# A change to a kernel

A Trainium2 kernel in raw Bass. Each change is traced through the code before it is run; then its result is given, and at the end why.

## The inputs

The reference program's inputs, by name, type and shape:

~~~text
x: float32 [8, 512, 256]
condB_zX: float32 [8]
condB_zY: float32 [8]
condB_zR: float32 [8]
itok_B_0_2: int32 [8]
L0_ffn_router_weight: float32 [256, 8]
L0_ffn_gate_up_proj: float32 [8, 256, 512]
L0_ffn_gate_up_proj_bias: float32 [8, 512]
L0_ffn_down_proj: float32 [8, 256, 256]
L0_ffn_down_proj_bias: float32 [8, 256]
L1_cond_W1: float32 [256, 64]
L1_cond_b1: float32 [64]
L1_cond_v: float32 [64]
L1_ffn_kernel: bfloat16 [256, 256]
L1_ffn_input_scale: float32 [1]
L1_ffn_kernel_scale: float32 [1]
L1_ffn_bias: bfloat16 [256]
~~~

## The kernel

This version passes the check below. Parts that the changes do not touch are left out, as marked.

~~~python
from contextlib import ExitStack
import concourse.bass as bass
from concourse import mybir
ALU = mybir.AluOpType
ACT = mybir.ActivationFunctionType
AX = mybir.AxisListType
F32 = mybir.dt.float32
F32R = mybir.dt.float32r
BF16 = mybir.dt.bfloat16
I32 = mybir.dt.int32
U32 = mybir.dt.uint32
P = 128
ALPHA, LIMIT = 1.702, 7.0
NEG = -1.0e30
EXPONENT_BITS = 0x7F800000
FP8_LEAST_NORMAL = 2.0 ** -6
FP8_GRID = 1.5 * 2.0 ** 20
# ... lines 18 to 32 left out
def ds(i, n=1):
    return bass.ds(i, n)
def wait_count(eng, semaphore, count):
    if not isinstance(count, int) or count > 0:
        eng.wait_ge(semaphore, count)
# ... lines 38 to 50 left out
def adaln_ffn_kernel(nc, x, zx, zy, zr, kinds, router_w, gate_up_w, gate_up_b, down_w, down_b,
                     w1, b1, v, ffn_k, in_scale, k_scale, ffn_b, out):
    B, S, H = x.shape
    E = router_w.shape[1]
    I = down_w.shape[1]
    A = w1.shape[1]
    F = ffn_k.shape[1]
    GU = 2 * I
    TB = S // P
    NT = B * TB
    KH, KI = H // P, I // P
    assert B == E and H == I == F == 256 and TB == 4 and B % 2 == 0
    UNROLL = 8
    MOST = (2 * B * S - E) // P + E
# ... lines 65 to 78 left out
    with ExitStack() as ctx:
        def sem(name):
            return ctx.enter_context(nc.semaphore(name))
        def memory(scope):
            return lambda name, shape, dt=F32: scope.enter_context(nc.sbuf_tensor(name, shape, dt))
        bank = [ctx.enter_context(nc.psum_tensor(f"bank{i}", [P, 512], F32)) for i in range(8)]
        sb = memory(ctx)
        X = sb("X", [P, NT, H])
        tok_w = sb("tok_w", [P, 2, NT])
        ident = sb("ident", [P, P])
        with ExitStack() as ab:
            sb = memory(ab)
            gu_hi = sb("gu_hi", [P, E, KH, GU], F32R)
# ... lines 92 to 100 stand in the diff
            with ExitStack() as a:
                sb = memory(a)
                x_hi = sb("x_hi", [P, 2, TB, H], F32R)
                x_lo = sb("x_lo", [P, 2, TB, H], F32R)
# ... lines 105 to 109 left out
                raw_gb = sb("raw_gb", [P, E * GU // P])
                raw_db = sb("raw_db", [P, E * H // P])
                flat_gb = sb("flat_gb", [P, 2, E * GU // P], F32R)
                flat_db = sb("flat_db", [P, 2, E * H // P], F32R)
# ... lines 114 to 118 left out
                router_sb = sb("router_sb", [P, KH, E])
                logits = sb("logits", [P, TB, E])
# ... lines 121 to 124 left out
                expert_f = sb("expert_f", [P, E])
                raw_row, NE = raw_gu[:].rearrange("p s k f -> p (s k f)"), E * NT
                part = lambda i, n: raw_row[:, i * NE:(i + n) * NE]
                pick = part(0, 2).rearrange("p (c e t) -> p c e t", c=2, e=E)
                follow, totals, upto = (part(i, 1).rearrange("p (e t) -> p e t", e=E) for i in (2, 3, 4))
                picked = part(5, 1).bitcast(BF16)[:, 0:NE].rearrange("p (e t) -> p e t", e=E)
                pair_no = raw_row[:, 6 * NE:6 * NE + 4 * NB].rearrange("p (v n) -> p v n", v=4)
                ends = sb("ends", [P, 6, E])
                ends_i = sb("ends_i", [P, 2, E], I32)
                slot_i = sb("slot_i", [P, 3, 2, NT], I32)
                slot_q = sb("slot_q", [P, 2, NT], BF16)
                slot_b = sb("slot_b", [P, 2, NT], BF16)
                column_i = sb("column_i", [P, P], I32)
# ... lines 138 to 146 left out
                row_i = sb("row_i", [P, 1], I32)
# ... lines 148 to 150 left out
                blk_i = sb("blk_i", [1, NB], I32)
                blk_f = sb("blk_f", [1, NB])
                blk_past = uT[0:1].rearrange("p k s -> p (k s)")[:, 0:NB * E].rearrange("p (n e) -> p n e", e=E)
                blk_e = sb("blk_e", [1, NB])
            with ExitStack() as b_:
# ... lines 156 to 159 left out
                gate = sb("gate", [P, 2, I])
                up = sb("up", [P, 2, I])
                tanh = sb("tanh", [P, 2, I])
                glu = sb("glu", [P, 2, I])
                act = sb("act", [P, 2, I])
# ... lines 165 to 167 left out
        sb = memory(ctx)
        X_hi = sb("X_hi", [P, NT, H + 2], F32R)
        X_lo = sb("X_lo", [P, NT, H + 2], F32R)
        kind_row = sb("kind_row", [1, 4, B])
        kind_row_i = sb("kind_row_i", [1, 2, B], I32)
# ... lines 173 to 178 left out
        counts = sb("counts", [P, 3, TB])
        counts_i = sb("counts_i", [P, TB], I32)
        ones_f = sb("ones_f", [P, P])
        row_no = sb("row_no", [P, 2], I32)
        col_no = sb("col_no", [P, 2, R], I32)
# ... lines 184 to 197 left out
        score_lhs = sb("score_lhs", [P, P], F32R)
        reach_lhs = sb("reach_lhs", [P, QS, R], F32R)
        max_rhs = sb("max_rhs", [P, P], F32R)
# ... lines 201 to 205 left out
        ident_b = sb("ident_b", [P, P], BF16)
        k_raw = sb("k_raw", [P, KH, F], BF16)
        k_quant = sb("k_quant", [P, KH, F], BF16)
        scales = sb("scales", [P, 5])
        bias_f = sb("bias_f", [P, F], BF16)
        decay_lhs = sb("decay_lhs", [P, R, QS, R], F32R)
        with ExitStack() as c1:
            sb = memory(c1)
            picks = sb("picks", [P, 2, 2, TB, H])
            xT_hi = sb("xT_hi", [P, 2, KH, S], F32R)
            xT_lo = sb("xT_lo", [P, 2, KH, S], F32R)
            hidden = sb("hidden", [A, 2, S])
            k_scaled = sb("k_scaled", [P, KH, F])
# ... lines 219 to 237 stand in the diff
            result = sb("result", [P, 2, TB, H])
        pool_const = sem("pool_const")
        diff_step = sem("diff_step")
        z_loaded = sem("z_loaded")
        router_loaded = sem("router_loaded")
        z_step = sem("z_step")
# ... lines 244 to 259 left out
        index_step = sem("index_step")
        top_ready = sem("top_ready")
        hi_ready = sem("hi_ready")
        gu_used = sem("gu_used")
# ... lines 264 to 269 stand in the diff
        ranks_ready = sem("ranks_ready")
        gap_ready = sem("gap_ready")
        odds_ready = sem("odds_ready")
# ... lines 273 to 325 left out
        falls_psum = sem("falls_psum")
# ... lines 327 to 330 left out
        fall_ready = sem("fall_ready")
        states_ready = sem("states_ready")
        probs_lo_ready = sem("probs_lo_ready")
# ... lines 334 to 339 stand in the diff
        bits_ready = sem("bits_ready")
        grid_ready = sem("grid_ready")
        lifted = sem("lifted")
        quant_ready = sem("quant_ready")
        quantT_psum = sem("quantT_psum")
# ... lines 345 to 353 left out
        logit_bank = bank[6][:, 0:TB * E].rearrange("p (t e) -> p t e", e=E)
        rank_bank = bank[7][:, 0:E * NT].rearrange("p (e t) -> p e t", t=NT)
        total_bank = bank[1][:, 0:E * NT].rearrange("p (e t) -> p e t", t=NT)
        turn_bank = bank[0][:, 0:2 * NB].rearrange("p (v n) -> p v n", v=2)
        W_DMAS, BIAS_DMAS, PLACE_DMAS = 2, 2, 6
# ... lines 359 to 371 stand in the diff
        @block.sync
        def _(sp):
            for i, z in enumerate((zx, zy, zr)):
                sp.dma_start(zs[:, i, :], z.partition_broadcast(P)).then_inc(z_loaded, 16)
            sp.dma_start(router_sb[:], router_w.rearrange("(k p) e -> p k e", p=P)).then_inc(router_loaded, 16)
            sp.dma_start(raw_gb[:], gate_up_b.rearrange("e (a f) -> (e a) f", a=P // E)).then_inc(bias_loaded, 16)
            sp.dma_start(raw_db[:], down_b.rearrange("e (a f) -> (e a) f", a=P // E)).then_inc(bias_loaded, 16)
            def load(n, s, k):
                wait_count(sp, x_hi_ready, n - 1)
                sp.dma_start(X[:, ds(n * TB, TB), 0:H],
                             x_v[ds(n)].rearrange("b p t h -> (b p) t h")).then_inc(x_loaded[s], 16)
                wait_count(sp, gu_used, n - 1)
                sp.dma_start(raw_gu[:, s], gate_up_v[ds(n)].rearrange("e p k f -> (e p) k f")).then_inc(w_loaded[s], 16)
                wait_count(sp, dn_used, n - 1)
# ... lines 386 to 391 stand in the diff
                    sp.dma_start(gu_bias[half:half + 1, two].bitcast(F32).rearrange("r e i -> r (e i)"),
                                 flat_gb[:, half, two * part:(two + 1) * part].bitcast(F32)
                                 ).then_inc(bias_placed, 16)
                sp.dma_start(dn_bias[half:half + 1].bitcast(F32).rearrange("r e i -> r (e i)"),
                             flat_db[:, half, :].bitcast(F32)).then_inc(bias_placed, 16)
            for s in range(UNROLL):
                sp.wait_ge(outs_stored[s], 16 * (NB // UNROLL))
            for dst, src in ((w1_sb[:], w1.rearrange("(k p) a -> p k a", p=P)),
                             (b1_sb[:], b1.rearrange("(a o) -> a o", o=1)),
                             (v_sb[:], v.rearrange("(a o) -> a o", o=1))):
                sp.dma_start(dst, src).then_inc(w1_loaded, 16)
            def load_y(n):
                s = n % 2
                for c, used in enumerate((mix_step, mixed)):
                    wait_count(sp, used, n - 1)
                    sp.dma_start(picks[:, s, c],
                                 y_v[c, ds(n)].rearrange("b p t h -> (b p) t h")).then_inc(y_loaded[c][s], 16)
            for n in range(2):
                load_y(n)
            for dst, src in ((kind_row_i[:, 0, :], kinds.rearrange("(o b) -> o b", o=1)),
# ... lines 412 to 415 left out
                sp.dma_start(dst, src).then_inc(c_loaded, 16)
# ... lines 417 to 419 left out
        def _(pool):
# ... lines 421 to 445 left out
            def step_a(n, s, k):
                xn = X[:, ds(n * TB, TB), :]
                pool.wait_ge(x_hi_ready, n + 1)
                pool.tensor_tensor(x_lo[:, s], xn[:, :, 0:H], x_hi[:, s].bitcast(F32),
                                   ALU.subtract).then_inc(x_lo_ready, 1)
                wait_count(pool, flow_step, 2 * n)
                pool.tensor_tensor(pair[:, :, 1:H - 1], xn[:, :, 0:H - 2], xn[:, :, 2:H],
                                   ALU.add).then_inc(pair_ready, 1)
                pool.tensor_tensor(pair[:, :, 0:H:H - 1], xn[:, :, 1:H - 1:H - 3], xn[:, :, 1:H - 1:H - 3],
                                   ALU.add).then_inc(pair_ready, 1)
                pool.wait_ge(hi_ready, 2 * n + 2)
                pool.tensor_tensor(dn_lo[:, ds(n)].rearrange("p e k h -> p (e k) h"), raw_dn[:, s],
                                   dn_hi[:, ds(n)].bitcast(F32).rearrange("p e k h -> p (e k) h"),
                                   ALU.subtract).then_inc(dn_used, 1)
            steps(pool, B, 2, step_a)
            for g in range(GROUPS):
                pool.wait_ge(is_b_ready, 2 * g + 1)
                wait_count(pool, turned, g - 1)
                pool.tensor_tensor(is_b_of[:, g % 2, :, 1, :], is_b[:, g % 2],
                                   tile_no[:, g * GT:(g + 1) * GT].unsqueeze(2).broadcast_to([P, GT, NB]),
                                   ALU.mult).then_inc(is_b_tile, 1)
# ... lines 467 to 487 left out
            pool.memset(X_hi[:, :, H:H + 2].bitcast(F32), 1.0).then_inc(ends_set, 1)
            pool.memset(X_lo[:, :, H:H + 2].bitcast(F32), 0.0).then_inc(ends_set, 1)
# ... lines 490 to 499 left out
            pool.affine_select(out=ident_b[:], in_=zeros[:], compare_op=ALU.not_equal, fill=1.0, base=0,
                               pattern=[[-1, P]], channel_multiplier=1).then_inc(tables, 1)
            def x_low(n):
                pool.wait_ge(X_hi_ready, n + 1)
                pool.tensor_tensor(X_lo[:, n * TB:(n + 1) * TB, 0:H], X[:, n * TB:(n + 1) * TB, 0:H],
                                   X_hi[:, n * TB:(n + 1) * TB, 0:H].bitcast(F32), ALU.subtract).then_inc(X_lo_ready, 1)
# ... lines 506 to 519 stand in the diff
                if n >= 2:
                    pool.wait_ge(result_stored[s], 16 * (n // 2))
                pool.tensor_tensor(result[:, s], X[:, n * TB:(n + 1) * TB, 0:H], ffn_sum[:],
                                   ALU.add).then_inc(result_ready, 1)
            def store(n):
# ... lines 525 to 542 stand in the diff
        def _(a):
            def step_a(n, s, k):
                after, last = later(n, s, k, 2, B), earlier(n, s, k, 1, 2)
                if after is not None:
# ... lines 547 to 554 left out
            def x_rounded(n, s, k):
                a.wait_ge(x_loaded[s], 16 * (k + 1))
                wait_count(a, lap_ready, 2 * (n - 1))
                a.activation(x_hi[:, s], X[:, ds(n * TB, TB), 0:H], ACT.Copy).then_inc(x_hi_ready, 1)
            def flow_begun(n, s, k):
# ... lines 560 to 562 left out
                a.activation(flow[:, s], X[:, ds(n * TB, TB), 0:H], ACT.Identity, scale=zs[:, ZRN, ds(n)],
                             bias=zs[:, SLOPE, ds(n)]).then_inc(flow_ready, 1)
            def weights_rounded(n, s, k):
                a.wait_ge(w_loaded[s], 16 * W_DMAS * (k + 1))
                a.activation(gu_hi[:, ds(n)].rearrange("p e k (two i) -> p (e k) two i", two=2),
                             raw_gu[:, s].rearrange("p k (i two) -> p k two i", two=2), ACT.Copy).then_inc(hi_ready, 1)
                a.activation(dn_hi[:, ds(n)].rearrange("p e k h -> p (e k) h"), raw_dn[:, s],
                             ACT.Copy).then_inc(hi_ready, 1)
            def keep(n, s, k):
                a.wait_ge(u_ready, n + 1)
                a.dma_start(u_v[ds(n)].rearrange("b p t h -> (b p) t h"), flow[:, s]).then_inc(u_kept[s], 16)
            def transposed(n, s, k):
                wait_count(a, logits_psum, n)
# ... lines 576 to 582 stand in the diff
            keep(B - 1, 1, 0)
            transposed(B - 1, 1, 0)
            a.wait_ge(gap_ready, 1)
            a.activation(odds[:, 1], odds[:, 0], ACT.Exp).then_inc(odds_ready, 1)
            a.wait_ge(slots_ready, 2)
            def rows_rounded(n, s, k):
                d = s % 2
                a.wait_ge(rowT_psum, n + 1)
                a.activation(rowT_hi[:, d], bank[2 + d][:, 0:KH * P].rearrange("p (k n) -> p k n", k=KH),
                             ACT.Copy).then_inc(rowT_hi_ready, 1)
# ... lines 593 to 600 left out
            def activate(n, s, k):
                a.wait_ge(gate_ready, n + 1)
                a.activation(tanh[:, s % 2], gate[:, s % 2], ACT.Tanh, scale=ALPHA).then_inc(tanh_ready, 1)
            def transposed_act(n, s, k):
                a.wait_ge(actT_psum, n + 1)
                a.activation(actT_hi[:, s % 2],
                             bank[4 + s % 2][:, 0:KI * P].rearrange("p (k n) -> p k n", k=KI),
                             ACT.Copy).then_inc(actT_hi_ready, 1)
            def finish_down(n, s, k):
# ... lines 610 to 612 left out
                a.activation(outs[:, s, :], bank[6 + s % 2][:, 0:H], ACT.Copy).then_inc(outs_ready, 1)
# ... lines 614 to 621 left out
            a.activation(w1_hi[:], w1_sb[:], ACT.Copy).then_inc(w1_split, 1)
            def scores_of(n):
                s = n % 2
                a.wait_ge(mixed, n + 1)
                a.activation(X_hi[:, n * TB:(n + 1) * TB, 0:H], X[:, n * TB:(n + 1) * TB, 0:H],
                             ACT.Copy).then_inc(X_hi_ready, 1)
                for half in range(KH):
                    a.wait_ge(xT_psum, 2 * n + half + 1)
                    a.activation(xT_hi[:, s, half], bank[2 * s + half][:], ACT.Copy).then_inc(xT_hi_ready, 1)
# ... lines 631 to 641 left out
            a.activation(score_col[:], score_bank.unsqueeze(1).broadcast_to([P, QS, R]),
                         ACT.Copy).then_inc(score_col_ready, 1)
            a.wait_ge(score_row_psum, 1)
            a.activation(score_row[:], bank[0][:, 0:P], ACT.Copy).then_inc(score_row_ready, 1)
            a.wait_ge(tables, POOL_TABLES)
            a.activation(score_lhs[0:2 * R], bank[0][0:2 * R, 0:P], ACT.Copy).then_inc(hi_set, 1)
# ... lines 648 to 653 left out
            a.activation(reach_lhs[0:2 * R], reach[0:2 * R].unsqueeze(1).broadcast_to([2 * R, QS, R]),
                         ACT.Copy).then_inc(hi_set, 1)
            a.wait_ge(max_ready, 1)
            a.activation(max_rhs[2 * R:P], row_max[2 * R:P], ACT.Copy).then_inc(hi_set, 1)
            def exponents(n):
                s = n % 2
                a.wait_ge(gaps_psum, n + 1)
                wait_count(a, pool_psum, TB * (n - 1))
                a.activation(probs_hi[:, s], bank[0][:], ACT.Exp).then_inc(probs_hi_ready, 1)
                wait_count(a, probs_lo_ready, n)
                a.activation(probs[:], bank[0][:], ACT.Exp).then_inc(probs_ready, 1)
                a.wait_ge(falls_psum, n + 1)
                a.activation(falls[:, s], bank[1][:], ACT.Exp).then_inc(falls_ready, 1)
                wait_count(a, falls_lo_ready, n)
# ... lines 668 to 697 stand in the diff
                if (last := earlier(n, s, k, 2, 2)) is not None:
                    route(*last)
                pe.wait_ge(x_lo_ready, n + 1)
                wait_count(pe, u_ready, n - 1)
                for g in range(2):
                    own = ((FIRST, MIDDLE), (MIDDLE, LAST))[g]
                    both, one, into, source = ((AFTER, BEFORE, 1, 0), (BEFORE, AFTER, 0, 3))[g]
                    pe.matmul(lap[s][g][:], diff[:, both], x_hi[:, s, 1:3, :], start=True, stop=False)
                    for half in (x_hi, x_lo):
                        pe.matmul(lap[s][g][:, into * H:(into + 1) * H], diff[:, one], half[:, s, source, :],
# ... lines 708 to 711 left out
                    mm = pe.matmul(lap[s][g][:], diff[:, both], x_lo[:, s, 1:3, :], start=False, stop=True)
                    mm.then_inc(lap_ready, 1)
                if (last := earlier(n, s, k, 1, 2)) is not None:
                    u_transposed(*last)
            def u_transposed(n, s, k):
                pe.wait_ge(u_ready, n + 1)
                wait_count(pe, uT_ready, 2 * n)
                for half in range(KH):
                    for t in range(TB):
                        mm = pe.transpose(uT_bank[half][:, t * P:(t + 1) * P],
                                          flow[:, s, t, half * P:(half + 1) * P], ident[:])
                    mm.then_inc(uT_psum, 1)
            def route(n, s, k):
                wait_count(pe, logits_ready, n)
                pe.wait_ge(uT_ready, 2 * n + 2)
                for t in range(TB):
                    for half in range(KH):
                        mm = pe.matmul(logit_bank[:, t, :], uT[:, half, t * P:(t + 1) * P], router_sb[:, half, :],
                                       start=(half == 0), stop=(half == KH - 1))
                mm.then_inc(logits_psum, 1)
# ... lines 732 to 741 left out
            for g in range(GROUPS):
# ... lines 743 to 745 left out
                for j in range(GT):
                    mm = pe.matmul(turn_bank, is_q[:, g % 2, j, :], is_b_of[:, g % 2, j],
                                   start=(g == 0 and j == 0), stop=(g == GROUPS - 1 and j == GT - 1))
                mm.then_inc(turned, 1)
            def rows_transposed(n, s, k):
                pe.wait_ge(rows_loaded[s], 16 * (k + 1))
                for half in range(KH):
                    mm = pe.transpose(bank[2 + s % 2][:, half * P:(half + 1) * P],
                                      rows[:, s, half * P:(half + 1) * P], ident[:])
                mm.then_inc(rowT_psum, 1)
            def split_product(acc, hi, lo, w_hi, w_lo, bias, expert, parts):
                pe.matmul(acc, ones2[:], bias, start=True, stop=False)
                for part in range(parts):
                    for left, right in ((hi, w_hi), (lo, w_hi), (hi, w_lo)):
                        mm = pe.matmul(acc, left[:, part, :],
# ... lines 761 to 763 left out
            def gate_up(n, s, k, expert):
                d = s % 2
                pe.wait_ge(rowT_lo_ready, n + 1)
                split_product(bank[d][:], rowT_hi[:, d], rowT_lo[:, d], gu_hi, gu_lo,
                              gu_bias[:, :, ds(expert), :].rearrange("r two e i -> r two (e i)"), expert, KH).then_inc(gu_psum, 1)
            def act_transposed(n, s, k):
                d = s % 2
                pe.wait_ge(act_ready, n + 1)
                for half in range(KI):
                    mm = pe.transpose(bank[4 + d][:, half * P:(half + 1) * P],
                                      act[:, d, half * P:(half + 1) * P], ident[:])
                mm.then_inc(actT_psum, 1)
            def down(n, s, k, expert):
                d = s % 2
                pe.wait_ge(actT_lo_ready, n + 1)
                split_product(bank[6 + d][:, 0:H], actT_hi[:, d], actT_lo[:, d], dn_hi, dn_lo,
                              dn_bias[:, ds(expert), :].rearrange("r e h -> r (e h)"), expert, KI).then_inc(down_psum, 1)
# ... lines 781 to 802 left out
            def x_transposed(n):
                s = n % 2
                pe.wait_ge(mixed, n + 1)
                for half in range(KH):
                    for t in range(TB):
                        mm = pe.transpose(bank[2 * s + half][:, t * P:(t + 1) * P],
                                          X[:, n * TB + t, half * P:(half + 1) * P], ident[:])
                    mm.then_inc(xT_psum, 1)
            def hide(n):
# ... lines 812 to 814 left out
                for half in range(KH):
                    for left, right in ((w1_hi, xT_hi), (w1_hi, xT_lo), (w1_lo, xT_hi)):
                        mm = pe.matmul(bank[4 + s][0:A, :], left[:, half, :], right[:, s, half, :],
                                       start=(half == 0 and left is w1_hi and right is xT_hi),
                                       stop=(half == KH - 1 and left is w1_lo))
                mm.then_inc(hidden_psum, 1)
            def score(n):
                pe.wait_ge(hidden_ready, n + 1)
                for t in range(TB):
                    mm = pe.matmul(score_bank[:, n * TB + t:n * TB + t + 1], hidden[:, n % 2, t * P:(t + 1) * P],
                                   v_sb[:], start=True, stop=True)
                mm.then_inc(score_psum, 1)
# ... lines 827 to 843 left out
            pe.transpose(bank[0][:, 0:P], score_col[:].rearrange("p q r -> p (q r)"), ident[:]).then_inc(score_row_psum, 1)
            pe.wait_ge(own_max_ready, 1)
            pe.matmul(max_bank, ones_f[:], own_max[:], start=True, stop=True).then_inc(own_max_psum, 1)
# ... lines 847 to 858 stand in the diff
                        mm = pe.matmul(bank[2][:, 0:H + 2], decay_lhs[:, n * TB + t].rearrange("p q m -> p (q m)"),
                                       half[:, n * TB + t, :], start=(t == 0 and half is X_hi),
                                       stop=(t == TB - 1 and half is X_lo))
                mm.then_inc(states_psum, 1)
            def pool_of(n):
                s = n % 2
# ... lines 865 to 877 stand in the diff
                qT = bank[5][:].bitcast(BF16)
# ... lines 879 to 885 stand in the diff
                wait_count(pe, ffn_ready, 2 * n)
                for t in range(TB):
                    for half in range(KH):
                        mm = pe.matmul(bank[6 + t // 2][:, (t % 2) * F:(t % 2 + 1) * F],
                                       quantT[:, half, t * P:(t + 1) * P], k_quant[:, half, :],
                                       start=(half == 0), stop=(half == KH - 1))
                    if t % 2:
                        mm.then_inc(ffn_psum, 1)
            def kind_of(n):
                return pe.value_load(kind_row_i[0:1, 1, n:n + 1], min_val=0, max_val=2)
            pe.wait_ge(X_lo_ready, B)
            pe.wait_ge(ends_set, 2)
# ... lines 898 to 916 stand in the diff
                                     op0=ALU.mult, op1=ALU.add).then_inc(z_step, 1)
            dve.wait_ge(pool_const, 6)
# ... lines 919 to 929 stand in the diff
            dve.wait_ge(pool_const, N_CONST_A)
            dve.wait_ge(bias_loaded, 16 * BIAS_DMAS)
            dve.tensor_scalar(raw_gb[:, 1:E * GU // P:2], raw_gb[:, 1:E * GU // P:2], 1.0, None,
                              ALU.add).then_inc(bias_step, 1)
            dve.tensor_copy(flat_db[:, 0, :], raw_db[:]).then_inc(bias_step, 1)
            dve.wait_ge(bias_step, 2)
            mixed_gb = raw_gb[:].rearrange("p (i two) -> p two i", two=2)
            flat = lambda i: flat_gb[:, i, :].rearrange("p (two i) -> p two i", two=2)
            dve.tensor_copy(flat(0), mixed_gb).then_inc(bias_step, 1)
            dve.tensor_tensor(flat_db[:, 1, :], raw_db[:], flat_db[:, 0, :].bitcast(F32),
                              ALU.subtract).then_inc(bias_step, 1)
            dve.wait_ge(bias_step, 4)
            dve.tensor_tensor(flat(1), mixed_gb, flat(0).bitcast(F32), ALU.subtract).then_inc(bias_step, 1)
            def step_a(n, s, k):
                u = flow[:, s]
                dve.wait_ge(flow_ready, n + 1)
                dve.tensor_tensor(u, u, X[:, ds(n * TB, TB), 0:H], ALU.mult).then_inc(flow_step, 1)
                dve.wait_ge(pair_ready, 2 * n + 2)
                dve.wait_ge(flow_step, 2 * n + 1)
                dve.scalar_tensor_tensor(out=u, in0=pair[:], scalar=zs[:, ZX, ds(n)], in1=u, op0=ALU.mult,
                                         op1=ALU.add).then_inc(flow_step, 1)
                dve.wait_ge(flow_step, 2 * n + 2)
                dve.wait_ge(lap_ready, 2 * n + 2)
                for g in range(2):
                    ug = u[:, 2 * g:2 * g + 2, :]
                    op = dve.scalar_tensor_tensor(out=ug, in0=lap[s][g][:].rearrange("p (t h) -> p t h", h=H),
                                                  scalar=zs[:, ZY, ds(n)], in1=ug, op0=ALU.mult, op1=ALU.add)
                op.then_inc(u_ready, 1)
                dve.wait_ge(hi_ready, 2 * n + 2)
                dve.tensor_tensor(gu_lo[:, ds(n)].rearrange("p e k (two i) -> p (e k) two i", two=2),
                                  raw_gu[:, s].rearrange("p k (i two) -> p k two i", two=2),
                                  gu_hi[:, ds(n)].bitcast(F32).rearrange("p e k (two i) -> p (e k) two i", two=2),
                                  ALU.subtract).then_inc(gu_used, 1)
                if (last := earlier(n, s, k, 2, 2)) is not None:
                    best_two(*last)
            def best_two(n, s, k):
                dve.wait_ge(logits_psum, n + 1)
                dve.tensor_copy(logits[:], logit_bank).then_inc(logits_ready, 1)
                wait_alone(dve, logits_ready, n + 1, z_step, N_Z)
# ... lines 969 to 971 left out
                wait_alone(dve, best_step, n + 1, z_step, N_Z)
# ... lines 973 to 976 left out
                dve.tensor_copy(top[:, ds(n * TB, TB), :], best[:, :, 0:2]).then_inc(top_ready, 1)
                dve.tensor_copy(top_i[:, ds(n * TB, TB), :], best_i[:, :, 0:2]).then_inc(top_ready, 1)
# ... lines 979 to 990 left out
            dve.tensor_tensor(odds[:, 0], top[:, :, 1], top[:, :, 0], ALU.subtract).then_inc(gap_ready, 1)
# ... lines 992 to 995 left out
            dve.tensor_tensor(picked, pick[:, 0], pick[:, 1], ALU.add).then_inc(picked_ready, 1)
# ... lines 997 to 1029 left out
            for g in range(GROUPS):
# ... lines 1031 to 1039 left out
                dve.tensor_scalar(is_b_of[:, d, :, 0, :], is_b[:, d], row_one[:, 0:1], None,
                                  ALU.mult).then_inc(is_b_ready, 1)
# ... lines 1042 to 1044 left out
            dve.tensor_scalar(block_expert[:], blk_e[:], float(E - 1), None, ALU.min).then_inc(experts_ready, 1)
# ... lines 1046 to 1053 left out
            dve.scalar_tensor_tensor(out=slot_dst[:], in0=pair_no[:, NUMBER], scalar=-1.0,
                                     in1=pair_no[:, OUTSIDE], op0=ALU.add,
                                     op1=ALU.add).then_inc(slots_ready, 1)
# ... lines 1057 to 1063 left out
            def rows_low(n, s, k):
                d = s % 2
                dve.wait_ge(rowT_hi_ready, n + 1)
                dve.tensor_tensor(rowT_lo[:, d], bank[2 + d][:, 0:KH * P].rearrange("p (k n) -> p k n", k=KH),
                                  rowT_hi[:, d].bitcast(F32), ALU.subtract).then_inc(rowT_lo_ready, 1)
# ... lines 1069 to 1076 left out
            def clip(n, s, k):
                d = s % 2
                dve.wait_ge(gu_psum, n + 1)
                dve.tensor_scalar(gate[:, d], bank[d][:, 0:I], LIMIT, 0.5, ALU.min,
                                  ALU.mult).then_inc(gate_ready, 1)
# ... lines 1082 to 1084 left out
                dve.tensor_tensor(glu[:, d], gate[:, d], up[:, d], ALU.mult).then_inc(glu_ready, 1)
            def activated(n, s, k):
# ... lines 1087 to 1089 left out
                dve.scalar_tensor_tensor(out=act[:, d], in0=tanh[:, d], scalar=1.0, in1=glu[:, d],
                                         op0=ALU.add, op1=ALU.mult).then_inc(act_ready, 1)
            def act_low(n, s, k):
                d = s % 2
                dve.wait_ge(actT_hi_ready, n + 1)
                dve.tensor_tensor(actT_lo[:, d], bank[4 + d][:, 0:KI * P].rearrange("p (k n) -> p k n", k=KI),
                                  actT_hi[:, d].bitcast(F32), ALU.subtract).then_inc(actT_lo_ready, 1)
# ... lines 1097 to 1102 left out
            dve.tensor_tensor(w1_lo[:], w1_sb[:], w1_hi[:].bitcast(F32), ALU.subtract).then_inc(w1_split, 1)
# ... lines 1104 to 1122 left out
            def xT_low(n):
                s = n % 2
                for half in range(KH):
                    dve.wait_ge(xT_hi_ready, 2 * n + half + 1)
                    dve.tensor_tensor(xT_lo[:, s, half], bank[2 * s + half][:],
                                      xT_hi[:, s, half].bitcast(F32), ALU.subtract).then_inc(xT_lo_ready, 1)
# ... lines 1129 to 1160 left out
            ROW, ROW_BATCH, KIND, PREFIX, POSTFIX, CLOZE, ONLY_POST, ONLY_PRE = range(8)
# ... lines 1162 to 1166 left out
            dve.tensor_scalar(place[:, ABOVE], place[:, COLUMN], kind_col[:, ROW:ROW + 1], NEG, ALU.is_le, ALU.mult)
# ... lines 1168 to 1170 left out
            kind = kind_col[:, KIND:KIND + 1]
            dve.tensor_scalar(kind_col[:, PREFIX:PREFIX + 1], kind, 0.0, NEG, ALU.not_equal, ALU.mult)
            dve.tensor_scalar(kind_col[:, POSTFIX:POSTFIX + 1], kind, 1.0, NEG, ALU.not_equal, ALU.mult)
            dve.tensor_scalar(kind_col[:, ONLY_POST:ONLY_POST + 1], kind, 1.0, NEG, ALU.is_equal, ALU.mult)
            table(dve.tensor_scalar(kind_col[:, ONLY_PRE:ONLY_PRE + 1], kind, 0.0, NEG, ALU.is_equal, ALU.mult))
            dve.tensor_tensor(kind_col[:, CLOZE:CLOZE + 1], kind_col[:, ONLY_POST:ONLY_POST + 1],
                              kind_col[:, ONLY_PRE:ONLY_PRE + 1], ALU.add)
            table(dve.tensor_scalar(chosen[:], place[:, BELOW], kind_col[:, ONLY_POST:ONLY_POST + 1], None, ALU.add))
            table(dve.scalar_tensor_tensor(out=chosen[:], in0=place[:, ABOVE],
                                           scalar=kind_col[:, ONLY_PRE:ONLY_PRE + 1], in1=chosen[:],
                                           op0=ALU.add, op1=ALU.max))
            table(dve.tensor_tensor(crossing[:], chosen[:], place[:, ELSE], ALU.add))
# ... lines 1183 to 1195 left out
            dve.tensor_scalar(own_max[:], ident[:, 0:R], from_left[:, P - 1:P], None, ALU.mult).then_inc(own_max_ready, 1)
# ... lines 1197 to 1199 left out
            stat(dve.tensor_scalar(row_max[:], from_left[:], kind_col[:, PREFIX:PREFIX + 1], None, ALU.add))
            stat(dve.scalar_tensor_tensor(out=row_max[:], in0=from_right[:], scalar=kind_col[:, POSTFIX:POSTFIX + 1],
                                          in1=row_max[:], op0=ALU.add, op1=ALU.max))
            stat(dve.scalar_tensor_tensor(out=row_max[:], in0=around[:], scalar=kind_col[:, CLOZE:CLOZE + 1],
                                          in1=row_max[:], op0=ALU.add, op1=ALU.max))
            dve.wait_ge(own_max_psum, 1)
            dve.tensor_tensor(gap[:], score_col[:, 0], max_bank, ALU.subtract).then_inc(gap_col_ready, 1)
            dve.tensor_tensor(reach[:], max_bank, crossing[:], ALU.add).then_inc(reach_ready, 1)
            dve.wait_ge(reach_ready, 1)
            stat(dve.tensor_reduce(reach_max[:], reach[:], AX.X, ALU.max))
            dve.tensor_scalar(row_max[:], row_max[:], reach_max[:, 0:1], -1.0, ALU.max, ALU.mult).then_inc(max_ready, 1)
            dve.wait_ge(hi_set, 5)
            dve.wait_ge(max_ready, 1)
            dve.tensor_tensor(score_lhs[R:2 * R], score_row[R:2 * R], score_lhs[R:2 * R].bitcast(F32),
                              ALU.subtract).then_inc(lo_set, 1)
            dve.tensor_tensor(reach_lhs[R:2 * R], reach[R:2 * R].unsqueeze(1).broadcast_to([R, QS, R]),
                              reach_lhs[R:2 * R].bitcast(F32), ALU.subtract).then_inc(lo_set, 1)
            dve.tensor_tensor(max_rhs[3 * R:P], row_max[3 * R:P], max_rhs[3 * R:P].bitcast(F32),
                              ALU.subtract).then_inc(lo_set, 1)
            dve.tensor_tensor(diagonal(QS - 1), decay[:], diagonal(0).bitcast(F32), ALU.subtract).then_inc(lo_set, 1)
            def lows(n):
# ... lines 1221 to 1223 left out
                dve.tensor_tensor(probs_lo[:, s], probs[:], probs_hi[:, s].bitcast(F32),
                                  ALU.subtract).then_inc(probs_lo_ready, 1)
                dve.wait_ge(falls_ready, n + 1)
                dve.wait_ge(fall_ready, n + 1)
                dve.tensor_tensor(falls[R:2 * R, s], fall[R:2 * R], falls[R:2 * R, s].bitcast(F32),
                                  ALU.subtract).then_inc(falls_lo_ready, 1)
# ... lines 1230 to 1269 stand in the diff
def kernel(**inputs):
    import numpy as np
    import concourse.bacc as bacc
    from concourse.bass_utils import run_bass_kernel_spmd
    nc = bacc.Bacc("TRN2", target_bir_lowering=False, num_devices=1)
    arrays, args = {}, []
    for name in _INS:
        a = np.ascontiguousarray(inputs[name])
        arrays[f"in_{name}"] = a
        args.append(nc.dram_tensor(f"in_{name}", a.shape, mybir.dt.from_np(a.dtype), kind="ExternalInput").ap())
    args.append(nc.dram_tensor("out_0", inputs["x"].shape, F32, kind="ExternalOutput").ap())
# ... lines 1281 to 1283 left out
~~~

## The check

Each version is built for the chip and then run in the instruction-level simulator with its race detector on. The run must end, and the outputs must be finite and agree with the reference within bounds. A version can fail by a data race, a semaphore race, a deadlock, NaN or inf, wrong values, a read of memory that it has not written, or a refusal by the build. The simulator fills memory that was never written with NaN and refuses most reads of bytes that still belong to an earlier tile.

## Change 1, to the kernel above

~~~diff
--- before.py
+++ after.py
@@ -92,9 +92,9 @@
             gu_lo = sb("gu_lo", [P, E, KH, GU], F32R)
             dn_hi = sb("dn_hi", [P, E, KI, H], F32R)
             dn_lo = sb("dn_lo", [P, E, KI, H], F32R)
-            gu_bias = sb("gu_bias", [2, 2, E, I], F32R)
-            dn_bias = sb("dn_bias", [2, E, H], F32R)
-            ones2 = sb("ones2", [2, P], F32R)
+            gu_bias = sb("gu_bias", [P, 2, E, I], F32R)
+            dn_bias = sb("dn_bias", [P, E, H], F32R)
+            ones2 = sb("ones2", [P, P], F32R)
             block_expert = sb("block_expert", [1, NB], I32)
             slot_src = sb("slot_src", [P, NB], U32)
             slot_dst = sb("slot_dst", [P, NB], U32)
@@ -219,19 +219,20 @@
             k_grid = sb("k_grid", [P, KH, F])
         with ExitStack() as c2:
             sb = memory(c2)
-            gaps_rhs = sb("gaps_rhs", [P, 2, TB, P], F32R)
+            gaps_rhs = sb("gaps_rhs", [P, B, TB, P], F32R)
             probs = sb("probs", [P, S])
             probs_hi = sb("probs_hi", [P, 2, S], F32R)
             probs_lo = sb("probs_lo", [P, 2, S], F32R)
             fall = sb("fall", [P, S])
             falls = sb("falls", [P, 2, S], F32R)
             states = sb("states", [P, 2, H + 2], F32R)
-            norm = sb("norm", [P, TB])
+            share = sb("share", [P, TB])
+            norm = sb("norm", [P, 2, TB])
             pooled = sb("pooled", [P, TB, H], BF16)
             scaled = sb("scaled", [P, TB, H])
-            grid = sb("grid", [P, TB, H])
-            lift = sb("lift", [P, TB, H])
-            quant = sb("quant", [P, TB, H], BF16)
+            grid = sb("grid", [P, 2, TB, H])
+            lift = sb("lift", [P, 2, TB, H])
+            quant = sb("quant", [P, 2, TB, H], BF16)
             quantT = sb("quantT", [P, KH, S], BF16)
             ffn = sb("ffn", [P, 2, TB, F], BF16)
             ffn_sum = sb("ffn_sum", [P, TB, F], BF16)
@@ -264,6 +265,7 @@
         dn_used = sem("dn_used")
         bias_loaded = sem("bias_loaded")
         bias_step = sem("bias_step")
+        bias_cleared = sem("bias_cleared")
         bias_placed = sem("bias_placed")
         route_step = sem("route_step")
         picked_ready = sem("picked_ready")
@@ -334,6 +336,8 @@
         falls_lo_ready = sem("falls_lo_ready")
         states_lo_ready = sem("states_lo_ready")
         pool_psum = sem("pool_psum")
+        sums_psum = sem("sums_psum")
+        share_ready = sem("share_ready")
         norm_ready = sem("norm_ready")
         pooled_ready = sem("pooled_ready")
         scaled_ready = sem("scaled_ready")
@@ -359,13 +363,14 @@
         MIDDLE, FIRST, LAST, BEFORE, AFTER = range(5)
         N_CONST_A = 8
         DIFF_STEPS = 14
-        N_Z = 9
+        N_Z = 10
         C_DMAS = 5
         GROUPS = 2 * NT // GT
         KIND_STEPS = 2
         POOL_TABLES = 10
         score_bank = bank[6][:, 0:R]
         kind_bank = bank[7][:, 0:1]
+        sums_bank = bank[1][:, 0:2 * TB].rearrange("p (t two) -> p t two", two=2)
         max_bank = bank[1][:, 0:R]
         diagonal = lambda q: decay_lhs[:].rearrange("p r q m -> p (r q m)")[:, q * R:q * R + (R - 1) * (QS * R + 1) + 1:QS * R + 1]
         block = ctx.enter_context(nc.Block())
@@ -386,6 +391,7 @@
                 sp.dma_start(raw_dn[:, s], down_v[ds(n)].rearrange("e p k h -> (e p) k h")).then_inc(w_loaded[s], 16)
             steps(sp, B, 2, load)
             sp.wait_ge(bias_step, 5)
+            sp.wait_ge(bias_cleared, 2)
             for half in range(2):
                 for two in range(2):
                     part = E * GU // P // 2
@@ -506,14 +512,14 @@
             for n in range(B):
                 x_low(n)
             def spread_gaps(n):
-                wait_count(pool, falls_psum, n - 1)
-                pool.tensor_tensor(gaps_rhs[:, n % 2], max_rhs[:].bitcast(F32).unsqueeze(1).broadcast_to([P, TB, P]),
+                pool.tensor_tensor(gaps_rhs[:, n], max_rhs[:].bitcast(F32).unsqueeze(1).broadcast_to([P, TB, P]),
                                    spread[:, 0, n * TB:(n + 1) * TB].bitcast(F32).unsqueeze(2).broadcast_to([P, TB, P]),
                                    ALU.mult).then_inc(spread_ready, 1)
             def quantized(n):
+                s = n % 2
                 pool.wait_ge(lifted, n + 1)
-                wait_count(pool, quantT_psum, n)
-                pool.tensor_tensor(quant[:], lift[:], grid[:], ALU.subtract).then_inc(quant_ready, 1)
+                wait_count(pool, quantT_psum, n - 1)
+                pool.tensor_tensor(quant[:, s], lift[:, s], grid[:, s], ALU.subtract).then_inc(quant_ready, 1)
             def add_up(n):
                 s = n % 2
                 pool.wait_ge(ffn_sum_ready, n + 1)
@@ -525,18 +531,14 @@
                 pool.wait_ge(result_ready, n + 1)
                 pool.dma_start(out_v[n], result[:, n % 2]).then_inc(result_stored[n % 2], 16)
             pool.wait_ge(lo_set, 4)
-            for n in range(2):
+            for n in range(B):
                 spread_gaps(n)
-            for n in range(B):
-                if n >= 3:
-                    add_up(n - 3)
-                    store(n - 3)
-                if n + 2 < B:
-                    spread_gaps(n + 2)
-                quantized(n)
-            for n in range(B - 3, B):
-                add_up(n)
-                store(n)
+            for n in range(B + 2):
+                if 1 <= n <= B:
+                    quantized(n - 1)
+                if n >= 2:
+                    add_up(n - 2)
+                    store(n - 2)
             for s in range(2):
                 pool.wait_ge(result_stored[s], 16 * (B // 2))
         @block.scalar
@@ -576,7 +578,7 @@
                 for half in range(KH):
                     a.wait_ge(uT_psum, 2 * n + half + 1)
                     a.activation(uT[:, half], uT_bank[half][:], ACT.Copy).then_inc(uT_ready, 1)
-            a.wait_ge(z_step, 2)
+            a.wait_ge(z_step, 3)
             x_rounded(0, 0, 0)
             flow_begun(0, 0, 0)
             steps_peeled(a, B, 2, step_a)
@@ -668,30 +670,37 @@
                 a.activation(fall[R:2 * R], bank[1][R:2 * R], ACT.Exp).then_inc(fall_ready, 1)
                 a.wait_ge(states_psum, n + 1)
                 a.activation(states[:, s], bank[2][:, 0:H + 2], ACT.Copy).then_inc(states_ready, 1)
-            def scale_up(n):
+            def pool_out(n):
+                a.wait_ge(norm_ready, n + 1)
+                wait_count(a, scaled_ready, n)
+                for j in range(TB):
+                    a.wait_ge(pool_psum, TB * n + j + 1)
+                    a.activation(pooled[:, j, :], bank[3 + j % 2][:, 0:H], ACT.Copy,
+                                 scale=norm[:, n % 2, j:j + 1]).then_inc(pooled_ready, 1)
                 a.wait_ge(pooled_ready, TB * (n + 1))
                 wait_count(a, lifted, n)
                 a.activation(scaled[:], pooled[:], ACT.Copy, scale=scales[:, 3:4]).then_inc(scaled_ready, 1)
-            def finish(n):
-                s = n % 2
+            def turned_quant(n):
                 a.wait_ge(quantT_psum, n + 1)
                 wait_count(a, ffn_psum, 2 * n)
                 a.activation(quantT[:], bank[5][:].bitcast(BF16).rearrange("p (k n) -> p k n", k=KH),
                              ACT.Copy).then_inc(quantT_ready, 1)
+            def ffn_out(n):
                 wait_count(a, ffn_sum_ready, n - 1)
                 for g in range(2):
                     a.wait_ge(ffn_psum, 2 * n + g + 1)
-                    a.activation(ffn[:, s, 2 * g:2 * g + 2, :], bank[6 + g][:].rearrange("p (t f) -> p t f", f=F),
+                    a.activation(ffn[:, n % 2, 2 * g:2 * g + 2, :], bank[6 + g][:].rearrange("p (t f) -> p t f", f=F),
                                  ACT.Copy, scale=scales[:, 2:3]).then_inc(ffn_ready, 1)
             exponents(0)
-            for n in range(B):
+            for n in range(B + 2):
                 if n + 1 < B:
                     exponents(n + 1)
                 if n >= 2:
-                    finish(n - 2)
-                scale_up(n)
-            finish(B - 2)
-            finish(B - 1)
+                    ffn_out(n - 2)
+                if n < B:
+                    pool_out(n)
+                if 1 <= n <= B:
+                    turned_quant(n - 1)
         @block.tensor
         def _(pe):
             def step_a(n, s, k):
@@ -847,12 +856,13 @@
             def exponents(n, kind):
                 pe.wait_ge(spread_ready, n + 1)
                 wait_count(pe, probs_ready, n)
-                pe.matmul(bank[0][:], score_lhs[:], gaps_rhs[:, n % 2].rearrange("p t n -> p (t n)"), start=True, stop=False)
+                pe.matmul(bank[0][:], score_lhs[:], gaps_rhs[:, n].rearrange("p t n -> p (t n)"), start=True, stop=False)
                 pe.matmul(bank[0][:].rearrange("p (t n) -> p t n", n=P), ident_b[:],
                           masks[:, ds(kind), :].broadcast_to([P, TB, P]), start=False, stop=True).then_inc(gaps_psum, 1)
                 wait_count(pe, fall_ready, n)
+                wait_count(pe, share_ready, n - 1)
                 pe.matmul(bank[1][:], reach_lhs[:].rearrange("p q r -> p (q r)"),
-                          gaps_rhs[:, n % 2].rearrange("p t n -> p (t n)"), start=True, stop=True).then_inc(falls_psum, 1)
+                          gaps_rhs[:, n].rearrange("p t n -> p (t n)"), start=True, stop=True).then_inc(falls_psum, 1)
                 wait_count(pe, states_lo_ready, n)
                 for t in range(TB):
                     for half in (X_hi, X_lo):
@@ -865,13 +875,20 @@
                 pe.wait_ge(probs_lo_ready, n + 1)
                 pe.wait_ge(falls_lo_ready, n + 1)
                 pe.wait_ge(states_lo_ready, n + 1)
+                pe.wait_ge(fall_ready, min(n + 2, B))
+                for j in range(TB):
+                    cols = slice(j * P, (j + 1) * P)
+                    pe.matmul(sums_bank[:, j, :], probs_hi[:, s, cols], X_hi[:, n * TB + j, H:H + 2], start=True, stop=False)
+                    pe.matmul(sums_bank[:, j, :], probs_lo[:, s, cols], X_hi[:, n * TB + j, H:H + 2], start=False, stop=False)
+                    mm = pe.matmul(sums_bank[:, j, :], falls[:, s, cols], states[:, s, H:H + 2], start=False, stop=True)
+                mm.then_inc(sums_psum, 1)
                 for j in range(TB):
                     wait_count(pe, pooled_ready, TB * n + j - 1)
-                    into, cols = bank[3 + j % 2][:, 0:H + 2], slice(j * P, (j + 1) * P)
-                    pe.matmul(into, probs_hi[:, s, cols], X_hi[:, n * TB + j, :], start=True, stop=False)
-                    pe.matmul(into, probs_lo[:, s, cols], X_hi[:, n * TB + j, :], start=False, stop=False)
-                    pe.matmul(into, probs_hi[:, s, cols], X_lo[:, n * TB + j, :], start=False, stop=False)
-                    pe.matmul(into, falls[:, s, cols], states[:, s], start=False, stop=True).then_inc(pool_psum, 1)
+                    into, cols = bank[3 + j % 2][:, 0:H], slice(j * P, (j + 1) * P)
+                    pe.matmul(into, probs_hi[:, s, cols], X_hi[:, n * TB + j, 0:H], start=True, stop=False)
+                    pe.matmul(into, probs_lo[:, s, cols], X_hi[:, n * TB + j, 0:H], start=False, stop=False)
+                    pe.matmul(into, probs_hi[:, s, cols], X_lo[:, n * TB + j, 0:H], start=False, stop=False)
+                    pe.matmul(into, falls[:, s, cols], states[:, s, 0:H], start=False, stop=True).then_inc(pool_psum, 1)
             def quant_transposed(n):
                 pe.wait_ge(quant_ready, n + 1)
                 wait_count(pe, quantT_ready, n)
@@ -879,7 +896,7 @@
                 for half in range(KH):
                     for t in range(TB):
                         mm = pe.transpose(qT[:, half * S + t * P:half * S + (t + 1) * P],
-                                          quant[:, t, half * P:(half + 1) * P], ident_b[:])
+                                          quant[:, n % 2, t, half * P:(half + 1) * P], ident_b[:])
                 mm.then_inc(quantT_psum, 1)
             def feed_forward(n):
                 pe.wait_ge(quantT_ready, n + 1)
@@ -898,19 +915,20 @@
             pe.wait_ge(lo_set, 4)
             pe.wait_ge(tables, POOL_TABLES)
             exponents(0, kind_of(0))
-            for n in range(B):
+            for n in range(B + 2):
                 if n + 1 < B:
                     exponents(n + 1, kind_of(n + 1))
-                pool_of(n)
-                if n >= 1:
-                    quant_transposed(n - 1)
                 if n >= 2:
                     feed_forward(n - 2)
-            feed_forward(B - 2)
-            quant_transposed(B - 1)
-            feed_forward(B - 1)
+                if n < B:
+                    pool_of(n)
+                if 1 <= n <= B:
+                    quant_transposed(n - 1)
         @block.vector
         def _(dve):
+            dve.memset(gu_bias[:].rearrange("p two e i -> p (two e i)").bitcast(F32), 0.0).then_inc(bias_cleared, 1)
+            dve.memset(dn_bias[:].rearrange("p e h -> p (e h)").bitcast(F32), 0.0).then_inc(bias_cleared, 1)
+            dve.memset(ones2[:].bitcast(F32), 0.0).then_inc(z_step, 1)
             dve.wait_ge(z_loaded, 48)
             dve.tensor_scalar(zs[:, ZRN, :], zs[:, ZR, :], -1.0, None, ALU.mult).then_inc(z_step, 1)
             dve.scalar_tensor_tensor(out=zs[:, SLOPE, :], in0=zs[:, ZX, :], scalar=-2.0, in1=zs[:, ZR, :],
@@ -919,11 +937,11 @@
             dve.tensor_copy(row_f[:], row_i[:]).then_inc(z_step, 1)
             dve.tensor_copy(expert_f[:], column_i[:, 0:E]).then_inc(z_step, 1)
             dve.tensor_copy(blk_f[:], blk_i[:]).then_inc(z_step, 1)
-            dve.wait_ge(z_step, 5)
+            dve.wait_ge(z_step, 6)
             dve.tensor_scalar(row_one[:], row_f[:], 1.0, None, ALU.add).then_inc(z_step, 1)
             dve.tensor_copy(column[:], column_i[:]).then_inc(z_step, 1)
             dve.tensor_copy(tile_no[:], slot_i[:, 2].rearrange("p c t -> p (c t)")).then_inc(z_step, 1)
-            dve.memset(ones2[:].bitcast(F32), 1.0).then_inc(z_step, 1)
+            dve.memset(ones2[0:2].bitcast(F32), 1.0).then_inc(z_step, 1)
             dve.wait_ge(z_step, N_Z)
             dve.wait_ge(diff_step, DIFF_STEPS)
             dve.tensor_copy(diff[:], diff_f).then_inc(matrix_ready, 1)
@@ -1230,40 +1248,40 @@
                 dve.wait_ge(states_ready, n + 1)
                 dve.tensor_tensor(states[2 * R:3 * R, s], bank[2][2 * R:3 * R, 0:H + 2],
                                   states[2 * R:3 * R, s].bitcast(F32), ALU.subtract).then_inc(states_lo_ready, 1)
-            def pooled_rows(n):
+            def norms(n):
                 kind = dve.value_load(kind_row_i[0:1, 1, n:n + 1], min_val=0, max_val=2)
-                wait_count(dve, scaled_ready, n)
-                for j in range(TB):
-                    dve.wait_ge(pool_psum, TB * n + j + 1)
-                    dve.reciprocal(norm[:, j:j + 1], bank[3 + j % 2][:, H:H + 1]).then_inc(norm_ready, 1)
-                    dve.wait_ge(norm_ready, TB * n + j + 1)
-                    dve.tensor_scalar(pooled[:, j, :], bank[3 + j % 2][:, 0:H], norm[:, j:j + 1],
-                                      counts[:, ds(kind), j], ALU.mult, ALU.mult).then_inc(pooled_ready, 1)
+                dve.wait_ge(sums_psum, n + 1)
+                dve.reciprocal(share[:], sums_bank[:, :, 0]).then_inc(share_ready, 1)
+                dve.wait_ge(share_ready, n + 1)
+                wait_count(dve, pooled_ready, TB * (n - 1))
+                dve.tensor_tensor(norm[:, n % 2], share[:], counts[:, ds(kind), :].rearrange("p k t -> p (k t)"),
+                                  ALU.mult).then_inc(norm_ready, 1)
             def rounding(n):
+                s = n % 2
                 dve.wait_ge(scaled_ready, n + 1)
-                wait_count(dve, quant_ready, n)
-                dve.tensor_scalar(grid[:].bitcast(I32), scaled[:].bitcast(I32), EXPONENT_BITS, None,
+                wait_count(dve, quant_ready, n - 1)
+                dve.tensor_scalar(grid[:, s].bitcast(I32), scaled[:].bitcast(I32), EXPONENT_BITS, None,
                                   ALU.bitwise_and).then_inc(bits_ready, 1)
                 dve.wait_ge(bits_ready, n + 1)
-                dve.tensor_scalar(grid[:], grid[:], FP8_LEAST_NORMAL, FP8_GRID, ALU.max,
+                dve.tensor_scalar(grid[:, s], grid[:, s], FP8_LEAST_NORMAL, FP8_GRID, ALU.max,
                                   ALU.mult).then_inc(grid_ready, 1)
                 dve.wait_ge(grid_ready, n + 1)
-                dve.tensor_tensor(lift[:], scaled[:], grid[:], ALU.add).then_inc(lifted, 1)
+                dve.tensor_tensor(lift[:, s], scaled[:], grid[:, s], ALU.add).then_inc(lifted, 1)
             def add_bias(n):
                 dve.wait_ge(ffn_ready, 2 * n + 2)
                 wait_count(dve, result_ready, n)
                 dve.tensor_tensor(ffn_sum[:], ffn[:, n % 2], bias_f[:].unsqueeze(1).broadcast_to([P, TB, F]),
                                   ALU.add).then_inc(ffn_sum_ready, 1)
             lows(0)
-            for n in range(B):
-                pooled_rows(n)
+            for n in range(B + 2):
+                if 1 <= n <= B:
+                    rounding(n - 1)
+                if n < B:
+                    norms(n)
                 if n + 1 < B:
                     lows(n + 1)
-                if n >= 3:
-                    add_bias(n - 3)
-                rounding(n)
-            for n in range(B - 3, B):
-                add_bias(n)
+                if n >= 2:
+                    add_bias(n - 2)
 _INS = ["x", "condB_zX", "condB_zY", "condB_zR", "itok_B_0_2", "L0_ffn_router_weight", "L0_ffn_gate_up_proj",
         "L0_ffn_gate_up_proj_bias", "L0_ffn_down_proj", "L0_ffn_down_proj_bias", "L1_cond_W1", "L1_cond_b1",
         "L1_cond_v", "L1_ffn_kernel", "L1_ffn_input_scale", "L1_ffn_kernel_scale", "L1_ffn_bias"]
~~~

### Trace

**Step 1. Hunks in order.**
- `gu_bias`, `dn_bias`, `ones2` grow from 2 partitions to P.
- `gaps_rhs` gets B slots. `share` is new, `norm` becomes [P,2,TB], and `grid`, `lift`, `quant` get two slots.
- New semaphores are `bias_cleared`, `sums_psum`, `share_ready`. `N_Z` goes 9 to 10. `sums_bank` is bank 1, columns 0 to 7.
- SP waits `bias_cleared` 2.
- Pool: all gaps are spread first, then a loop of B+2 trips. ACT: `z_step` 3, `pool_out`, `turned_quant`, `ffn_out`.
- PE: separate sums matmuls, pool products of H columns, new order. DVE: three memsets, `norms`, slotted `rounding`, new order.

**Step 2. Bias operands.** Does K=128 bring in unwritten rows? `gu_bias` and `dn_bias` are memset whole on DVE, and `ones2[:]` is memset to 0, then `ones2[0:2]` to 1. Rows 2 to 127 contribute 0 times 0. The two bias rows come by DMA after `sp.wait_ge(bias_cleared, 2)`, so memset and DMA are ordered. PE's wait on `bias_placed` is left out. All starts are at partition 0.

**Step 3. `z_step` counts.** Increments before the inner wait: memset 1, ZRN 2, SLOPE 3, `row_f` 4, `expert_f` 5, `blk_f` 6. `dve.wait_ge(z_step, 6)` matches, and it also orders the two `ones2` memsets. Four more give 10 = `N_Z`. ACT needs ZRN and SLOPE, and waits 3. Any literal wait on `z_step` in left-out lines cannot be checked.

**Step 4. Space.** S = 512 and TB = 4. The slices at R, 2R, 3R and P point to R = 32, so NT = 32 and B = 8. Bytes per partition in c2: gaps 16384, probs 2048, hi and lo 8192, fall 2048, falls 4096, states 2064, share and norm 48, pooled 2048, scaled 4096, grid and lift 16384, quant 4096, quantT 2048, ffn 4096, ffn_sum 2048, result 8192. The sum is 77888. X 32768, X_hi and X_lo 66048, decay_lhs 16384 bring it to 193088. Other printed persistent buffers add about 6.2 KB, so about 199.3 KB against about 208 KiB (the Trainium skill's SBUF page). That leaves about 13.5 KB for some 25 hidden lines, mostly of at most 512-byte tiles. The total cannot be completed, but it seems to fit. The bias tiles grow nothing, as the reservation already spans all partitions.

**Step 5. Overlay of c1.** `gaps_rhs` now fills 16384 bytes, exactly over `picks`. `spread_gaps(0)` follows `pool.wait_ge(lo_set, 4)`. The `lo_set` increments depend on scores, which depend on every `mixed`, `xT` and `hidden` use. Later c2 tiles are written behind `gaps_psum`, hence behind the same point.

**Step 6. Bank 1, PE against ACT.** Trip n=0: PE issues `exponents(1)`, whose falls product fills bank 1, then `pool_of(0)` wants to write the sums there. It waits `fall_ready` min(2,8)=2, raised by ACT's `fall` activation of exponents(1), the last ACT read of bank 1. Trip 3 waits 5, raised by exponents(4). Trip 7 waits 8, raised by exponents(7), and no later one exists. ACT is strict FIFO and the increment sits on the last reader, so the earlier `falls` read is covered.

**Step 7. Bank 1, PE against DVE.** Sums(n) are read by `reciprocal(share)`, which increments `share_ready` to n+1. The next writer is `exponents(n+2)`, with `wait_count(pe, share_ready, (n+2)-1)`, i.e. n+1. For n=0, exponents(2) waits 1. The last write, sums(7), has no follower. No collision opens up.

**Step 8. Accumulation bits.** Four groups of two columns share bank 1. Each has start, middle, stop consecutively, before the next `start=True`. Per the Trainium skill's PSUM page, first_mm clears bits, not data, so finished columns survive. The groups never interleave. Operands have two fp32r columns, and X_lo's columns there hold 0.0, so dropping X_lo changes nothing.

**Step 9. `share` and `norm`.** The multiply waits `share_ready` n+1. Could `reciprocal(n)` overwrite `share` while multiply(n-1) reads? `pool_of(n-1)` at j=3 waits `pooled_ready` 4(n-1)+2, which needs ACT's `norm_ready` n. Sums(n) come later on PE, so multiply(n-1) is complete. `norm[:, n%2]` waits `pooled_ready` 4(n-1), meaning ACT has read all of n-2. The reciprocal reads one PSUM tensor, and `counts` is [P,1,4] flattened to [P,4]; both are legal on VectorE. ACT's `scale=norm[:, n % 2, j:j + 1]` is a [P,1] pointer, as the activation page allows.

**Step 10. Pool banks and pooled.** PE at j waits `pooled_ready` 4n+j-1: the product two earlier has been evacuated from bank 3+j%2. ACT rewrites `pooled` after `scaled_ready` n and reads it after `pooled_ready` 4(n+1). `scaled` waits `lifted` n. The order of multiplications changes only rounding.

**Step 11. Two-slot rounding.** `rounding(m)` waits `quant_ready` m-1: quantized(m-2) has read the slot. `quantized(m)` waits `quantT_psum` m-1: the transpose of m-2 is done. m=2 waits 1 in both, the right count.

**Step 12. Deadlock, trip 0.** PE exponents(1) needs `states_lo_ready` 1, given by `lows(0)` before the DVE loop. ACT exponents(1) needs `pool_psum` 0 and `falls_lo_ready` 1. PE pool_of(0) then gets `fall_ready` 2. DVE norms(0) gets `sums_psum` 1 before `lows(1)`, and the sums do not need lows(1). ACT pool_out(0) gets `norm_ready` 1.

**Step 13. Trip 3.** PE exponents(4): `share_ready` 3 from norms(2), trip 2. PE feed_forward(1): `quantT_ready` 2 from ACT turned_quant(1), trip 2, which needs PE quant_transposed(1), Pool quantized(1), DVE rounding(1), all trip 2. ACT ffn_out(1) needs feed_forward(1), issued before pool_of(3). DVE rounding(2) needs `scaled_ready` 3 from pool_out(2), trip 2. norms(3) needs only the sums. ACT pool_out(3) needs `lifted` 3 for scaled, from rounding(2). quant_transposed(2) needs quantized(2), trip 3. Every edge points backwards.

**Step 14. Tail.** Trip 8: feed_forward(6), quant_transposed(7), ffn_out(6), then turned_quant(7) waits `ffn_psum` 14, met by feed_forward(6). Rounding(7), quantized(7), add_up(6) follow. Trip 9: feed_forward(7), ffn_out(7), add_bias(7), add_up(7), store(7). `result_stored` reaches 64 per slot. Bank 5 is guarded by `quantT_ready` n, banks 6 and 7 by `ffn_ready` 2n.

**Step 15. Double-slot reuse of probs and states.** ACT exponents(n+1) waits `pool_psum` 4n, which follows both the sums and the pool products of n-1 in PE order. That covers `probs_hi`, `falls` and `states`, and transitively `probs_lo`.

**Step 16. Weighing.** No fault was found. The riskiest new access is the sums written into bank 1 between two falls products; `pe.wait_ge(fall_ready, min(n + 2, B))` and `wait_count(pe, share_ready, n - 1)` close it. Residual risk lies in hidden `z_step` waits and the space total. The forecast is a pass.

Verdict before the run: it passes the check (chance of passing: 85 in 100).

### Result

The version passed the check. It also gave the right result on a Trainium2 chip.

## Why change 1 passed

A near version failed with a data race:

~~~text
PsumBankConflict: PSUM bank conflict (core 0): DVE READ(bank3) and the earlier PE WRITE(bank3) both use PSUM bank 3, partitions 0-31, and nothing orders them: the earlier instruction is PE instruction #1803 and engine DVE is only synchronized with PE instructions through #1799.
Prior Instruction I-4988 :  PE Matmult out=[dt.float32@bank3_set:[[512, 128], [1, 256]]] in=[dt.float32r@states_set:[[516, 128], [1, 256]], dt.float32r@falls_set:[[1024, 128], [1, 128]]] start_tensor_calc=False stop_tensor_calc=True tile_size=(128, 128) tile_position=(0, 0)  update:S[pool_psum]++1
[cut]
~~~

From that version to this one:

~~~diff
--- before.py
+++ after.py
@@ -371,5 +371,5 @@
         score_bank = bank[6][:, 0:R]
         kind_bank = bank[7][:, 0:1]
-        sums_bank = bank[3][:, 2 * H - 2 * TB:2 * H].rearrange("p (t two) -> p t two", two=2)
+        sums_bank = bank[1][:, 0:2 * TB].rearrange("p (t two) -> p t two", two=2)
         max_bank = bank[1][:, 0:R]
         diagonal = lambda q: decay_lhs[:].rearrange("p r q m -> p (r q m)")[:, q * R:q * R + (R - 1) * (QS * R + 1) + 1:QS * R + 1]
@@ -861,4 +861,5 @@
                           masks[:, ds(kind), :].broadcast_to([P, TB, P]), start=False, stop=True).then_inc(gaps_psum, 1)
                 wait_count(pe, fall_ready, n)
+                wait_count(pe, share_ready, n - 1)
                 pe.matmul(bank[1][:], reach_lhs[:].rearrange("p q r -> p (q r)"),
                           gaps_rhs[:, n].rearrange("p t n -> p (t n)"), start=True, stop=True).then_inc(falls_psum, 1)
@@ -875,5 +876,5 @@
                 pe.wait_ge(falls_lo_ready, n + 1)
                 pe.wait_ge(states_lo_ready, n + 1)
-                wait_count(pe, norm_ready, n)
+                pe.wait_ge(fall_ready, min(n + 2, B))
                 for j in range(TB):
                     cols = slice(j * P, (j + 1) * P)
~~~

The change gives the row sums their own matmuls. PE issues all twelve, increments `sums_psum`, and goes straight on to the pool products in banks 3 and 4 while DVE runs `dve.reciprocal(share[:], sums_bank[:, :, 0])`.

The near version kept the sums in bank 3. Its message fits: DVE is synchronized through PE #1799, likely the last sums matmul, and #1803 is the fourth matmul of a product, 256 columns wide, with `update:S[pool_psum]++1`. The DVE reader is likely the reciprocal. Different columns do not help, because the message and the Trainium skill's PSUM page both count by bank and quadrant.

Here `sums_bank = bank[1][:, 0:2 * TB]...` keeps that read away from banks 3 and 4. Bank 1 then has to be shared with the falls product. `pe.wait_ge(fall_ready, min(n + 2, B))` holds the sums until ACT's last read of bank 1. `wait_count(pe, share_ready, n - 1)` holds the falls product of n until reciprocal n-2 is complete. No falls product separates sums(6) from sums(7). There `pool_of(6)` already waits on `pooled_ready`, which needs ACT after `norm_ready` 7, hence after that reciprocal.

The trace in hindsight. Steps 6 and 7 decided it, with the right cause.

Step 7 is false at one trip: "The next writer is `exponents(n+2)`" fails for n=6. There is no exponents(8), and the next bank 1 writer is sums(7). It is ordered by `pooled_ready` 25 inside `pool_of(6)`, and by `probs_lo_ready` 8, since DVE issues `lows(7)` after `norms(6)`.

Step 13 is too short in "norms(3) needs only the sums": its multiply also waits `pooled_ready` 8, as step 9 says. That count comes from pool_out(0) and pool_out(1), the latter in trip 1, so no deadlock follows.

Step 14 has the order wrong in "Rounding(7), quantized(7), add_up(6) follow": rounding(7) and quantized(7) must precede turned_quant(7), which waits `quantT_psum` 8.

The space total in step 4 (199,260 bytes recounted, plus unseen buffers) and the unseen `z_step` and `bias_placed` waits rested on left-out lines. The pass settles that the build fits and these waits hold.

To carry over. When a small matmul result is split out so that another engine reads it while PE continues, check every later PE write to its PSUM bank and quadrants, including the last trips where the usual next writer is absent, whatever columns are used.
